# A change to a kernel

A Trainium2 kernel in raw Bass. Each change is traced through the code before it is run; then its result is given, and at the end why.

## The inputs

From the reference program:

~~~python
kernel_name = 'mk_decoder_preln_d1_seqx_r2_2d5325'
~~~

The reference program's inputs, by name, type and shape:

~~~text
x: float32 [4, 2048, 512]
ctx_1024: float32 [4, 128, 512]
mask_BxS2_bf1: bool [4, 128]
L0_attn_qkv_w: float32 [1536, 512]
L0_attn_qkv_b: float32 [1536]
L0_attn_out_w: float32 [512, 512]
L0_attn_out_b: float32 [512]
L0_xattn_Wq: float32 [512, 512]
L0_xattn_bq: float32 [512]
L0_xattn_Wk: float32 [512, 512]
L0_xattn_bk: float32 [512]
L0_xattn_Wv: float32 [512, 512]
L0_xattn_bv: float32 [512]
L0_xattn_Wo: float32 [512, 512]
L0_xattn_bo: float32 [512]
L0_ffn_Win: float32 [512, 64]
L0_ffn_bin_: float32 [64]
L0_ffn_W1: float32 [64, 16]
L0_ffn_b1: float32 [64, 16]
L0_ffn_W2: float32 [64, 16]
L0_ffn_b2: float32 [64]
L0_ffn_Wout: float32 [64, 512]
L0_ffn_bout: float32 [512]
~~~

## The kernel

This version passes the check below. Parts that the changes do not touch are left out, as marked.

~~~python
from contextlib import ExitStack
import numpy as np
import concourse.bass as bass
from concourse import mybir
F32 = mybir.dt.float32
F32R = mybir.dt.float32r
F16 = mybir.dt.float16
U8 = mybir.dt.uint8
ALU = mybir.AluOpType
ACT = mybir.ActivationFunctionType
AX = mybir.AxisListType
P = 128
D = 512
DK = D // P
R = 4
S = 2048
H = 16
DH = D // H
C = 128
TILES = S // P
# ... lines 21 to 26 left out
M = 64
INNER = 16
PAIRS = INNER // 2
PASSES = ((0, 0), (0, 1), (1, 0))
def wait(eng, sem, count):
    if isinstance(count, int) and count <= 0:
        return
    eng.wait_ge(sem, count)
def wait_each(eng, *pairs):
    pairs = [(sem, count if isinstance(count, int) else eng.snap(count)) for sem, count in pairs]
    for sem, count in pairs:
        wait(eng, sem, count)
def bcast(ap, n):
    return ap.rearrange("p (a b) -> p a b", b=1).to_broadcast([ap.shape[0], ap.shape[1], n])
# ... lines 41 to 50 left out
        step(j, j % 2)
def is_step(j, n):
    return isinstance(j, int) and j == n
# ... lines 54 to 59 stand in the diff
        def sb(name, shape, dt=F32):
            return stack.enter_context(nc.sbuf_tensor(name, shape, dt))
        def sem(name):
            return stack.enter_context(nc.semaphore(name))
        ident, wqkv = keep["ident"], keep["wqkv"]
        with ExitStack() as early:
            stage_w = [early.enter_context(nc.sbuf_tensor(f"stage_w{h}", [P, DK, D], F32)) for h in range(2)]
        with ExitStack() as early:
            q_first = [early.enter_context(nc.sbuf_tensor(f"q_first{h}", [P, DK, R * P], F32R)) for h in range(2)]
# ... lines 69 to 74 stand in the diff
            wk = [sb0(f"wk{h}", [P, DK, D], F32R) for h in range(2)]
            ctxT = [sb0(f"ctxT{h}", [P, DK, R * C], F32R) for h in range(2)]
            ctx = sb0("ctx", [P, R, D])
            vT = sb0("vT", [P, DK, R * C])
            with ExitStack() as later:
                klo = later.enter_context(nc.sbuf_tensor("klo", [P, DK, R * C], F32R))
            kT = sb0("kT", [P, DK, R * C])
            vparts = sb0("vparts", [P, R, 2, D], F16)
            raw2 = sb0("raw2", [P, DK, D])
            mask = sb0("mask", [P, R * C])
            maskfill = sb0("maskfill", [P, R * C], F32R)
            raw1 = sb0("raw1", [P, DK, D])
            shift = sb0("shift", [P, 3, D])
            mask8 = sb0("mask8", [P, R * C], U8)
        qk = sb("qk", [P, 2, R, D])
        xres = [sb(f"xres{p}", [P, R, D]) for p in range(2)]
        v = sb("v", [P, R, D])
        prod = sb("prod", [P, R, D])
        attn = sb("attn", [P, R, D])
        aT = [[sb(f"aT{b}_{h}", [P, DK, P], F32R) for h in range(2)] for b in range(2)]
# ... lines 95 to 100 left out
        with ExitStack() as early:
# ... lines 102 to 107 left out
        fill = sb("fill", [P, 1])
# ... lines 109 to 123 left out
        ob = [stack.enter_context(nc.psum_tensor(f"ob{i}", [P, 512], F32)) for i in range(2)]
        x_in_sem = [keep["x_in"], sem("x_in1")]
        x1_out = keep["x1_out"]
# ... lines 127 to 129 left out
        res_done = sem("res_done")
        xt_psum, xt_hi, xt_lo = sem("xt_psum"), sem("xt_hi"), sem("xt_lo")
        qkv_psum, qkv_sb = sem("qkv_psum"), sem("qkv_sb")
        qk_mul, qk_sum, top_done, sub_done, exp_done, tot_done, rcp_done, prob_done = (
            sem("qk_mul"), sem("qk_sum"), sem("top_done"), sem("sub_done"), sem("exp_done"), sem("tot_done"),
            sem("rcp_done"), sem("prob_done"))
        pv_mul, pv_half, attn_dve = sem("pv_mul"), sem("pv_half"), sem("attn_dve")
        pool_step, attn_pool = sem("pool_step"), sem("attn_pool")
        at_psum, at_hi, at_lo = sem("at_psum"), sem("at_hi"), sem("at_lo")
        out_psum, x1_done = sem("out_psum"), sem("x1_done")
# ... lines 140 to 142 left out
        p_hi, p_lo = sem("w_hi"), sem("w_lo")
# ... lines 144 to 155 left out
        first = [(w_in["wv"], wv[0][:, :, :], wv[1][:, :, :]), (w_in["wk"], wk[0][:, :, :], wk[1][:, :, :]),
# ... lines 157 to 162 left out
        st_out = keep["st_out"]
        in_bq, last_stats = sem("in_bq"), sem("last_stats")
        x0m_done, x0n_done, x0_psum, x0_hi, x0_lo = (sem(f"x0_{n}") for n in ("m", "n", "psum", "hi", "lo"))
# ... lines 166 to 168 left out
        w_hi, w_lo = sem("cw_hi"), sem("cw_lo")
# ... lines 170 to 183 left out
        def _(sp):
            def rows(j):
                return bass.ds(j * P, P) if isinstance(j, int) else bass.ds(sp.snap(j * P), P)
            def load_piece(n):
                wait(sp, p_lo, FREED[n])
                sp.dma_start(raw[SLOT[n]][:, :, :],
                             first[n][0].rearrange("(k p) n -> p k n", p=P)).then_inc(in_raw[SLOT[n]], 16)
            def store_ctx():
                sp.wait_ge(mask_rows, 1)
                sp.dma_start(scratch["mask"].rearrange("r p c -> p r c"),
                             maskfill[:, :].rearrange("p (r c) -> p r c", c=C).bitcast(F32)).then_inc(m_out, 16)
# ... lines 195 to 207 left out
            sp.dma_start(shift[:, :, :].rearrange("p c n -> p (c n)"),
                         b_in["bqkv"].rearrange("(o n) -> o n", o=1).to_broadcast([P, 3 * D])).then_inc(in_bias, 16)
            sp.dma_start(w_first[:, :, :].rearrange("p c n -> p (c n)"),
                         w_in["wqkv"][0:1, :].to_broadcast([P, 3 * D])).then_inc(in_bias, 16)
# ... lines 212 to 214 left out
            sp.dma_start(bout[:, :], b_in["bout"].rearrange("(o n) -> o n", o=1).to_broadcast([P, D])
                         ).then_inc(in_bout, 16)
            def step(j, p):
# ... lines 218 to 222 left out
                if has(j, 2):
                    at = rows(j + 2)
                    wait_each(sp, (xn_done, R * (j + 1)), (res_done, j + 1))
                    sp.dma_start(x[p][:, :, :],
                                 x_in[:, at, :].rearrange("t p d -> p t d")).then_inc(x_in_sem[p], 16)
                if is_step(j, TILES - 1):
# ... lines 229 to 233 left out
                    sp.wait_ge(res_done, TILES - 1)
                    for q in range(2):
                        sp.wait_ge(x1_out[q], 16 * (R // 2))
                        sp.wait_ge(st_out[q], 16 * (R // 2))
                    sp.dma_start(x[0][:, :, :],
                                 x1_dram[0, 0:R * P, :].rearrange("(t p) d -> p t d", p=P)).then_inc(keep["x1_in"], 16)
                    sp.dma_start(keep["st"][:, :, :],
                                 st_dram[0, 0:R * P, :].rearrange("(t p) c -> p t c", p=P)).then_inc(keep["x1_in"], 16)
# ... lines 242 to 247 stand in the diff
                    sp.dma_start(x1_dram[:, at, :].rearrange("t p d -> p t d"),
                                 xres[1 - p][:, :, :]).then_inc(x1_out[1 - p], 16)
                if has(j, -2):
                    at = rows(j - 2)
# ... lines 252 to 254 left out
                    sp.dma_start(st_dram[:, at, :].rearrange("t p c -> p t c"), st[p][:, :, :]).then_inc(st_out[p], 16)
            run_self_steps(sp, step)
        @block.gpsimd
        def _(pool):
            def weigh(a, t):
# ... lines 260 to 262 left out
                wait(pool, at_psum, R * (a - 1) + t + 1)
                for s in (0, 2):
# ... lines 265 to 271 left out
                    dst = attn[:, t, :] if s == 0 else prod_pool[:, 0, :]
                    nc.gpsimd.tensor_tensor(dst, prod_pool[:, 0, :], prod_pool[:, 1, :],
                                            ALU.add).then_inc(pool_step, 1)
                pool.wait_ge(pool_step, base + 4)
                nc.gpsimd.tensor_tensor(attn[:, t, :], attn[:, t, :], prod_pool[:, 0, :],
                                        ALU.add).then_inc(attn_pool, 1)
                pool.wait_ge(attn_pool, 2 * a + t - 1)
            def step(j, p):
# ... lines 280 to 299 left out
                if has(j):
                    wait(pool, ssq_done, R * (j - 1))
                    if isinstance(j, int):
                        wait(pool, x1_out[p], 16 * (j // 2))
                    else:
                        wait(pool, x1_out[p], 8 * (j - p))
# ... lines 306 to 308 left out
                    last.then_inc(res_done, 1)
            def first_norm():
                pool.wait_ge(keep["x1_in"], 32)
                pool.wait_ge(res_done, TILES)
                pool.wait_ge(xn_done, R * TILES)
                for i in range(R):
                    nc.gpsimd.tensor_tensor(x[1][:, i, :], x[0][:, i, :], keep["st"][:, i, 0:1].to_broadcast([P, D]),
                                            ALU.add).then_inc(x0m_done, 1)
# ... lines 317 to 335 left out
        def _(pe):
# ... lines 337 to 355 left out
            def transpose_row(bank, src, t):
                for k in range(DK):
                    last = nc.tensor.transpose(tb[bank][:, k * P:(k + 1) * P], src[:, t, k * P:(k + 1) * P],
                                               ident[:, :])
                return last
            def step(j, p):
                def turn_free(n):
                    kind, t = TB_TURNS[n - 2] if n >= 2 else TB_TURNS[n + 6]
                    at = j if n >= 2 else j - 1
                    if kind == "a":
                        wait(pe, at_lo, R * (at - 1) + t + 1) if has(at, -1) else None
                    else:
                        wait(pe, xt_lo, R * (at + 1) + t + 1) if has(at, 1) and not is_step(at, -2) else None
                def attn_T(t):
                    if not has(j, -1):
                        return
                    a = j - 1
                    if t < 2:
                        wait(pe, attn_dve, 2 * a + t + 1)
                    else:
                        wait(pe, attn_pool, 2 * a + t - 1)
                    n = TB_TURNS.index(("a", t))
                    turn_free(n)
                    transpose_row(n % 2, attn, t).then_inc(at_psum, 1)
# ... lines 380 to 388 left out
                if is_step(j, -1):
# ... lines 390 to 394 left out
                    xn_T(2)
                    key_products(2)
                    xn_T(3)
# ... lines 398 to 403 stand in the diff
                    for k in range(DK):
                        last = nc.tensor.transpose(qb[i][:, k * P:(k + 1) * P], x[1][:, i, k * P:(k + 1) * P], ident[:, :])
                    last.then_inc(x0_psum, 1)
                def first_queries(m):
                    pe.wait_ge(x0_lo, R)
                    pe.wait_ge(w_lo, 1)
# ... lines 410 to 417 left out
                if is_step(j, TILES):
                    for i in range(R):
                        first_norm_T(i)
# ... lines 421 to 432 stand in the diff
                for t in range(R):
                    products(j, p, R + t)
                    xn_T(t)
                attn_T(0)
                products(j, p, 8)
                attn_T(1)
                output_projection(j, 0)
                products(j, p, 9)
                attn_T(2)
                output_projection(j, 1)
                products(j, p, 10)
                attn_T(3)
                output_projection(j, 2)
                products(j, p, 11)
                output_projection(j, 3)
            def output_projection(j, t):
                if not has(j, -1):
                    return
                a_ = j - 1
                if is_step(j, 1) and t == 0:
                    pe.wait_ge(p_lo, 6)
                wait(pe, at_lo, R * a_ + t + 1)
                wait(pe, x1_done, R * a_ + t - 1)
                n = 0
                for k in range(DK):
                    for a, b in PASSES:
                        last = nc.tensor.matmul(ob[t % 2][:, :], aT[t % 2][a][:, k, :],
                                                wout[b][:, k, :], start=(n == 0), stop=(n == 11))
                        n += 1
                last.then_inc(out_psum, 1)
# ... lines 463 to 499 left out
        def _(act):
            def step(j, p):
                def a_hi(t):
# ... lines 503 to 505 left out
                    wait(act, at_psum, R * a + t + 1)
                    wait(act, out_psum, R * a + t - 1)
# ... lines 508 to 518 left out
                def take(g):
# ... lines 520 to 522 left out
                    if g == 0:
                        wait(act, qk_sum, R * j)
                    if g == 2 * R:
                        wait(act, attn_pool, 2 * j)
                        wait(act, attn_dve, 2 * j)
                    wait(act, qkv_psum, N_QKV * j + g + 1)
                    dst = v[:, t, :] if c == 2 else qk[:, c, t, :]
                    nc.scalar.activation(dst, qb[g % 4][:, :], ACT.Copy,
                                         scale=SCALE if c == 0 else 1.0).then_inc(qkv_sb, 1)
                def first_hi(n):
# ... lines 533 to 535 left out
                    nc.scalar.activation(first[n][1], raw[SLOT[n]][:, :, :], ACT.Copy).then_inc(p_hi, 1)
                def split_hi(n, k=None):
                    loads, (whi, _), staging = pieces[n]
                    act.wait_ge(in_w[n], 16 * len(loads))
                    act.wait_ge(qkv_psum, N_QKV * (TILES - 1) + R * min(n + 1, 3))
                    if n == 1:
                        nc.scalar.activation(whi[:, k, :], staging[:, k, :], ACT.Copy,
                                             scale=keep["vscale"][:, k:k + 1]).then_inc(w_hi, 1)
                    else:
                        nc.scalar.activation(whi, staging[:, :, :], ACT.Copy).then_inc(w_hi, 1)
# ... lines 546 to 551 left out
                def first_norm_hi(i):
                    act.wait_ge(x0_psum, i + 1)
                    nc.scalar.activation(xT[1][0][:, :, i * P:(i + 1) * P], qb[i][:, :], ACT.Copy).then_inc(x0_hi, 1)
# ... lines 555 to 561 stand in the diff
                    if not has(j, -2):
                        return
                    b = j - 2
                    wait(act, x1_done, R * b + t + 1)
                    wait(act, var1_done, b)
                    nc.scalar.activation(unused[:, t, :], xres[p][:, t, :], ACT.Copy,
                                         accum_out=sum1[:, t:t + 1]).then_inc(sum1_done, 1)
                def x1_mean():
# ... lines 570 to 573 left out
                    if isinstance(j, int):
                        wait(act, st_out[p], 16 * (b // 2))
                    else:
                        wait(act, st_out[p], 8 * (b - p))
                    nc.scalar.activation(st[p][:, :, 0], sum1[:, :], ACT.Copy, scale=-1.0 / D).then_inc(mean1_done, 1)
                def x1_square(t):
# ... lines 580 to 583 left out
                    nc.scalar.activation(unused[:, t, :], xres[p][:, t, :], ACT.Square, bias=st[p][:, t, 0:1],
# ... lines 585 to 598 left out
                if is_step(j, TILES):
# ... lines 600 to 609 left out
                    x1_square(2)
                    x1_square(3)
                    x1_variance()
# ... lines 613 to 620 stand in the diff
                    return
                if is_step(j, TILES + 1):
                    return
# ... lines 624 to 659 left out
                if is_step(j, -1):
                    first_hi(3)
                    for r in range(R):
                        act.wait_ge(v_trans, r + 1)
                        nc.scalar.activation(vparts[:, r, 0, :], (tb + ob)[r][:, :], ACT.Copy).then_inc(v_h, 1)
# ... lines 665 to 679 left out
            for i, name in enumerate(("bk", "bv")):
                act.dma_start(bkv[:, i, :], b_in[name]).then_inc(in_bkv, 16)
            act.dma_start(keep["bq"][:, :], b_in["bq"]).then_inc(in_bq, 16)
            run_self_steps(act, step)
        @block.vector
        def _(dve):
            def step(j, p):
                a = j - 1
                def score_mul(t):
# ... lines 689 to 692 left out
                    wait(dve, qk_sum, R * j + t)
                    wait(dve, attn_dve, 2 * j)
                    nc.vector.tensor_tensor(prod[:, 0:n, :], qk[:, 1, 0:n, :],
                                            qk[:, 0, t:t + 1, :].to_broadcast([P, n, D]), ALU.mult).then_inc(qk_mul, 1)
                def score_sum(t):
# ... lines 698 to 701 left out
                    nc.vector.tensor_reduce(logit[:, t, 0:n, :].rearrange("p s h -> p (s h)"),
                                            prod[:, 0:n, :].rearrange("p s (h d) -> p (s h) d", d=DH),
                                            AX.X, ALU.add).then_inc(qk_sum, 1)
                def stats_of(n, ahead):
                    wait_x(dve, j, p, ahead)
# ... lines 707 to 710 left out
                def variance_of(n):
# ... lines 712 to 716 left out
                    nc.vector.tensor_scalar(vare[:, :], mv[:, :, 1], EPS, None, ALU.add).then_inc(var_done, 1)
# ... lines 718 to 724 left out
                def softmax_top():
                    if not has(j):
                        return
                    wait(dve, qk_sum, R * (j + 1))
# ... lines 729 to 731 left out
                    wait(dve, attn_pool, 2 * j)
                    nc.vector.tensor_tensor(prob[:, :, :, :], logit[:, :, :, :],
                                            top[:, :, :].rearrange("p t (o h) -> p t o h", o=1)
                                            .to_broadcast([P, R, R, H]), ALU.subtract).then_inc(sub_done, 1)
                def softmax_norm():
# ... lines 737 to 739 left out
                    nc.vector.tensor_reduce(total[:, :, :], prob[:, :, :, :].rearrange("p t s h -> p t h s"),
                                            AX.X, ALU.add).then_inc(tot_done, 1)
# ... lines 742 to 744 left out
                    nc.vector.tensor_tensor(prob[:, :, :, :], prob[:, :, :, :],
                                            total[:, :, :].rearrange("p t (o h) -> p t o h", o=1)
                                            .to_broadcast([P, R, R, H]), ALU.mult).then_inc(prob_done, 1)
                def weigh_mul(t):
                    if not has(j, -1):
                        return
                    wait(dve, prob_done, a + 1)
                    wait(dve, qkv_sb, N_QKV * (a + 1))
                    wait(dve, attn_dve, 2 * a + t)
                    nc.vector.tensor_tensor(prod[:, :, :].rearrange("p s (h d) -> p (s h) d", d=DH),
                                            v[:, :, :].rearrange("p s (h d) -> p (s h) d", d=DH),
                                            bcast(prob[:, t, :, :].rearrange("p s h -> p (s h)"), DH),
                                            ALU.mult).then_inc(pv_mul, 1)
                def weigh_sum(t):
                    if not has(j, -1):
                        return
                    wait(dve, pv_mul, 2 * a + t + 1)
                    nc.vector.tensor_tensor(prod[:, 0:2, :], prod[:, 0:2, :], prod[:, 2:4, :],
                                            ALU.add).then_inc(pv_half, 1)
                    wait(dve, pv_half, 2 * a + t + 1)
                    wait(dve, at_psum, R * (a - 1) + t + 1)
                    nc.vector.tensor_tensor(attn[:, t, :], prod[:, 0, :], prod[:, 1, :],
                                            ALU.add).then_inc(attn_dve, 1)
                def a_lo(t):
                    if not has(j, -1):
                        return
                    wait(dve, at_hi, R * a + t + 1)
                    nc.vector.tensor_tensor(aT[t % 2][1][:, :, :].rearrange("p k n -> p (k n)"),
                                            tb[TB_TURNS.index(("a", t)) % 2][:, :],
                                            aT[t % 2][0][:, :, :].rearrange("p k n -> p (k n)").bitcast(F32),
                                            ALU.subtract).then_inc(at_lo, 1)
# ... lines 776 to 784 left out
                def take_x1(t):
                    if not has(j, -1):
                        return
                    wait(dve, out_psum, R * a + t + 1)
                    wait(dve, res_done, a + 1)
                    nc.vector.tensor_tensor(xres[1 - p][:, t, :], ob[t % 2][:, :], xres[1 - p][:, t, :],
                                            ALU.add).then_inc(x1_done, 1)
                def split_lo(n, k=None):
                    _, (whi, wlo), staging = pieces[n]
                    if n == 1:
                        dve.wait_ge(w_hi, 1 + k + 1)
                        nc.vector.scalar_tensor_tensor(out=wlo[:, k, :], in0=staging[:, k, :],
                                                       scalar=keep["vscale"][:, k:k + 1],
                                                       in1=whi[:, k, :].bitcast(F32),
                                                       op0=ALU.mult, op1=ALU.subtract).then_inc(w_lo, 1)
                    else:
                        dve.wait_ge(w_hi, 1 if n == 0 else DK + n)
                        nc.vector.tensor_tensor(wlo, staging[:, :, :], whi.bitcast(F32), ALU.subtract).then_inc(w_lo, 1)
# ... lines 803 to 806 left out
                                            xT[1][0][:, :, tok].bitcast(F32), ALU.subtract).then_inc(x0_lo, 1)
                def first_queries_lo(m):
                    dve.wait_ge(q0_hi, m + 1)
# ... lines 810 to 820 stand in the diff
                    dve.wait_ge(st_out[1 - p], 16 * (TILES // 2 - 1))
                    nc.vector.tensor_scalar(st[1 - p][:, :, 0], mv[:, :, 0], -1.0, None, ALU.mult).then_inc(mean1_done, 1)
                    dve.wait_ge(rstd1_done, TILES - 1)
                    nc.vector.tensor_scalar(vare1[:, :], mv[:, :, 1], EPS, None, ALU.add).then_inc(var1_done, 1)
                def first_lo(n):
                    dve.wait_ge(p_hi, n + 1)
                    nc.vector.tensor_tensor(first[n][2], raw[SLOT[n]][:, :, :], first[n][1].bitcast(F32),
# ... lines 828 to 840 left out
                if is_step(j, TILES):
                    softmax_norm()
                    for i in range(R):
# ... lines 844 to 868 stand in the diff
                if is_step(j, TILES + 1):
                    return
                softmax_norm()
# ... lines 872 to 878 left out
                weigh_mul(0)
                weigh_sum(0)
                weigh_mul(1)
                weigh_sum(1)
# ... lines 883 to 892 left out
                if is_step(j, TILES - 1):
                    split_lo(0)
# ... lines 895 to 902 left out
                a_lo(0)
                score_mul(2)
                a_lo(1)
                score_sum(2)
                take_x1(0)
                score_mul(3)
                a_lo(2)
                take_x1(1)
                score_sum(3)
                a_lo(3)
# ... lines 913 to 915 left out
                if has(j, 2):
                    stats_of(j + 2, 2)
# ... lines 918 to 926 stand in the diff
                nc.vector.tensor_scalar(mask[:, :], mask8[:, :], -1.0, 1.0, ALU.mult, ALU.add).then_inc(mask_inv, 1)
                dve.wait_ge(mask_inv, 1)
                nc.vector.tensor_scalar(maskfill[:, :], mask[:, :], fill[:, 0:1], None, ALU.mult).then_inc(mask_rows, 1)
                dve.wait_ge(mask_rows, 1)
                nc.vector.tensor_scalar(mask[:, :], mask8[:, :], SCALE, None, ALU.mult).then_inc(mask_f, 1)
# ... lines 932 to 942 left out
            def keys():
                dve.wait_ge(in_bkv, 32)
                for m in range(DK):
                    dve.wait_ge(k_prod, m + 1)
                    nc.vector.scalar_tensor_tensor(out=kT[:, m, :], in0=qb[m][:, :], scalar=bkv[:, 0, m:m + 1], in1=mask[:, :],
                                                   op0=ALU.add, op1=ALU.mult).then_inc(k_masked, 1)
# ... lines 949 to 953 left out
            def values():
                for r in range(R):
                    dve.wait_ge(v_h, r + 1)
                    nc.vector.tensor_tensor(vparts[:, r, 1, :], (tb + ob)[r][:, :], vparts[:, r, 0, :], ALU.subtract).then_inc(v_l, 1)
            nc.vector.memset(fill[:, :], 0.0).then_inc(fill_ready, 1)
# ... lines 959 to 993 left out
def active(j, kind, i):
    shift = {"pv": -(i == 0), "aT": -(i < 2), "wo": -(i < 2), "x2T": -(i < 3), "pT": 0,
# ... lines 996 to 1000 left out
ENDING = [(END, "pT", 14), (END, "pT", 15), (TILES, "aT", 0), (END, "x2T", 3), (TILES, "pv", 0), (TILES, "wo", 0),
# ... lines 1002 to 1005 left out
PLACE = {turn: n for n, turn in enumerate(RING)}
# ... lines 1007 to 1010 left out
def bank_before(j, turn):
    at = PLACE[(j, *turn)] - 4
    if at < 0:
# ... lines 1014 to 1019 stand in the diff
            return stack.enter_context(nc.sbuf_tensor(name, shape, dt))
        def sem(name):
            return stack.enter_context(nc.semaphore(name))
        ident, vscale = keep["ident"], keep["vscale"]
        wq, wo, win, wf = keep["wq"], keep["wo"], keep["win"], keep["wf"]
# ... lines 1025 to 1042 stand in the diff
        prob = sb("prob_c", [P, H, C])
        pT = [sb(f"pT{h}", [C, H, P], F16) for h in range(2)]
        attn = sb("attn_c", [P, D])
# ... lines 1046 to 1056 left out
                                     (("stats", [P, 6]), ("mv", [P, 2]), ("vare", [P, 1]), ("rstd", [P, 1])))
        sc = [stack.enter_context(nc.psum_tensor(f"sc{m}", [P, 512], F32)) for m in range(4)]
        ring = [stack.enter_context(nc.psum_tensor(f"ring{i}", [P, 512], F32)) for i in range(4)]
# ... lines 1060 to 1069 stand in the diff
        scored, topped, exped, summed = sem("scored"), sem("topped"), sem("exped"), sem("summed")
# ... lines 1071 to 1096 stand in the diff
            def tokens(first, count):
                first = first if isinstance(first, int) else sp.snap(first)
                return bass.ds(first, count)
# ... lines 1100 to 1103 left out
            def step(j, p):
                if has(j, 1):
                    at = tokens((j + 1) * (R * P), R * P)
                    wait(sp, xn_done, R * j)
                    wait(sp, res_done, R * (j + 1))
# ... lines 1109 to 1111 left out
                    store(j - 1, 1 - p, 3)
                for t in range(R - 1):
                    if active(j, "out", t):
# ... lines 1115 to 1126 stand in the diff
                for t in range(R):
                    sp.wait_ge(stored[p][t], 16 * (TILES // 2))
        @block.gpsimd
        def _(pool):
            def step(j, p):
                def norm(i):
                    over = 4 * j + i + 1
                    wait(pool, psum["xT"], over - 4)
                    nc.gpsimd.tensor_tensor(xn[:, i, :], x1[:, i, :], st[:, i, 0:1].to_broadcast([P, D]),
                                            ALU.add).then_inc(xm_done, 1)
                    wait(pool, xm_done, over)
                    nc.gpsimd.tensor_tensor(xn[:, i, :], xn[:, i, :], st[:, i, 1:2].to_broadcast([P, D]),
                                            ALU.mult).then_inc(xn_done, 1)
                def residual(i, j=j):
                    wait(pool, taken["wo"], 4 * (j - 1) + i + 1)
                    nc.gpsimd.tensor_tensor(xr[(j + 1) % 2][:, i, :], x1[:, i, :], bo[:, :], ALU.add).then_inc(res_done, 1)
                def norm2(j, t):
# ... lines 1144 to 1152 left out
                    else:
                        wait(pool, psum["x2T"], over - 2)
                        nc.gpsimd.tensor_tensor(at, x2[pp][:, tt, :], mv2[:, 0:1].to_broadcast([P, D]),
                                                ALU.subtract).then_inc(x2m_done, 1)
                        wait(pool, x2m_done, over)
                        wait(pool, rstd2_done, over)
                        nc.gpsimd.tensor_tensor(at, at, rstd2[:, 0:1].to_broadcast([P, D]), ALU.mult).then_inc(xn2_done, 1)
# ... lines 1160 to 1165 stand in the diff
                    wait(pool, x1_in, 32 * (j + 2))
                    norm(0)
                    norm(1)
# ... lines 1169 to 1186 left out
        def _(pe):
# ... lines 1188 to 1201 left out
            def step(j, p):
                def scores(t):
# ... lines 1204 to 1206 left out
                    if t == 0:
                        wait(pe, taken["q"], 4 * j)
                        wait(pe, k_in, 32 * (j + 1))
                        wait(pe, relu_done, PAIRS * (j - 1))
                    wait(pe, exped, 16 * j + 4 * t)
                    for i in range(4):
                        part = slice(DH * i, DH * (i + 1))
# ... lines 1214 to 1216 left out
                    for n, (a, b) in enumerate(PASSES):
                        for m in range(DK):
                            for i in range(4):
                                part = slice(DH * i, DH * (i + 1))
# ... lines 1221 to 1223 left out
                                if done:
                                    last.then_inc(scored, 1)
                def prob_T(i):
# ... lines 1227 to 1230 left out
                    dst = bank(j, ("pT", i))
                    for h in range(4):
                        last = nc.tensor.transpose(dst[:, h * P:(h + 1) * P], prob[:, 4 * g + h, :], ident[:, :])
                    last.then_inc(psum["pT"], 1)
                def attn_T(t, j=j):
                    if not active(j, "aT", t):
                        return
                    wait(pe, taken["pv"], TURNS_OVER["aT"](j, t))
                    transpose_tile(bank(j, ("aT", t)), attn).then_inc(psum["aT"], 1)
                def ffn_out(t, j=j):
# ... lines 1241 to 1245 left out
                    dst = bank(j, ("out", t))
                    product(dst[:, :], [([gT[0][:, cols], gT[1][:, cols]],
                                         [wf[0][:, :, :], wf[1][:, :, :]])]).then_inc(psum["out"], 1)
                def out_proj(t, j=j):
# ... lines 1250 to 1252 left out
                    dst = bank(j, ("wo", t))
                    product(dst[:, :], [([aT[0][:, k, :], aT[1][:, k, :]], [wo[0][:, k, :], wo[1][:, k, :]])
                                        for k in range(DK)]).then_inc(psum["wo"], 1)
                def norm_T(i):
# ... lines 1257 to 1259 left out
                    transpose_tile(bank(j, ("xT", i)), xn[:, i, :]).then_inc(psum["xT"], 1)
                def values(t, j=j):
# ... lines 1262 to 1266 left out
                    if t == 1:
                        pe.wait_ge(v_in[pp], 16 * (j // 2 + 1))
                    dst = bank(j, ("pv", t))
# ... lines 1270 to 1274 left out
                    last.then_inc(psum["pv"], 1)
                def norm2_T(t, j=j):
# ... lines 1277 to 1279 left out
                    transpose_tile(bank(j, ("x2T", t)), xn2[:, TURNS_OVER["x2T"](j, t) % 2, :]).then_inc(psum["x2T"], 1)
# ... lines 1281 to 1290 left out
                def queries(m):
# ... lines 1292 to 1295 left out
                    dst = bank(j, ("q", m))
# ... lines 1297 to 1361 left out
        def _(act):
# ... lines 1363 to 1476 left out
        def _(dve):
# ... lines 1478 to 1481 left out
            def step(j, p):
# ... lines 1483 to 1552 left out
                def statistics(t, j=j):
# ... lines 1554 to 1563 left out
                    nc.vector.tensor_scalar(vare2[:, :], mv2[:, 1:2], EPS, None, ALU.add).then_inc(var2_done, 1)
                def normalise(t, j=j):
# ... lines 1566 to 1569 left out
                    wait(dve, taken["pv"], over - 1)
                    nc.vector.reciprocal(rtotal[:, :], total[:, (t - 1) % 2, :]).then_inc(summed, 1)
                    wait(dve, summed, over)
                    wait(dve, psum["pv"], over)
                    wait(dve, psum["aT"], over - 1)
                    nc.vector.tensor_tensor(attn[:, :].rearrange("p (h d) -> p h d", d=DH),
                                            ring[bank_of(j, ("pv", t))][:, :].rearrange("p (h d) -> p h d", d=DH),
                                            bcast(rtotal[:, :], DH), ALU.mult).then_inc(taken["pv"], 1)
# ... lines 1578 to 1647 left out
                if is_step(j, 0):
                    dve.wait_ge(in_small, 16 * len(small))
                    dve.wait_ge(consts, 1)
                    nc.vector.scalar_tensor_tensor(out=hinge[:, 1, :], in0=hinge[:, 0, :], scalar=bin_[:, 0:1],
                                                   in1=hinge[:, 1, :], op0=ALU.mult, op1=ALU.add).then_inc(hinge_ready, 1)
                for m in range(DK):
# ... lines 1654 to 1658 left out
                    if has(j, 1):
                        wait(dve, hi["q"], TURNS_OVER["q"](j, m))
                        nc.vector.scalar_tensor_tensor(out=q[1][:, m, :], in0=ring[bank_of(j, ("q", m))][:, :],
                                                       scalar=bq[:, m:m + 1], in1=q[0][:, m, :].bitcast(F32),
                                                       op0=ALU.add, op1=ALU.subtract).then_inc(taken["q"], 1)
            nc.vector.memset(b2[M:2 * M, :], 0.0).then_inc(consts, 1)
            run_steps(dve, step)
def build_program(nc, x, ctx, mask, w, b, out, debug_x1=None):
    x1_dram = debug_x1 if debug_x1 is not None else nc.dram_tensor("x1_scratch", [R, S, D], F32).ap()
    st_dram = nc.dram_tensor("st_scratch", [R, S, 2], F32).ap()
    scratch = {"k": nc.dram_tensor("k_scratch", [R, P, 2, DK, C], F32).ap(),
               "v": nc.dram_tensor("v_scratch", [R, C, 2, D], F16).ap(),
               "mask": nc.dram_tensor("mask_scratch", [R, P, C], F32).ap()}
    with ExitStack() as stack:
        def sb(name, shape, dt=F32):
            return stack.enter_context(nc.sbuf_tensor(name, shape, dt))
        keep = {"ident": sb("ident", [P, P]), "vscale": sb("vscale", [P, DK])}
        keep["x_tile"] = sb("x_tile0", [P, R, D])
# ... lines 1677 to 1683 stand in the diff
        keep["wqkv"] = [sb(f"wqkv{h}", [P, DK, 3 * D], F32R) for h in range(2)]
        for name, first, width in (("wq", 0, D), ("wo", D, D), ("win", 2 * D, 2 * M), ("wf", 2 * D + 2 * M, P)):
            keep[name] = [part[:, :, first:first + width] for part in keep["wqkv"]]
        first_block(nc, x, ctx, mask, x1_dram, st_dram, w, b, scratch, keep)
        if debug_x1 is None:
            cross_block(nc, x1_dram, st_dram, scratch, w, b, out, keep)
def kernel(**inputs):
# ... lines 1691 to 1694 left out
    def dram(name, array):
        arrays[name] = np.ascontiguousarray(array)
        return nc.dram_tensor(name, arrays[name].shape, mybir.dt.from_np(arrays[name].dtype),
# ... lines 1698 to 1704 left out
    b = {name: dram(f"in_{name}", given[key]) for name, key in (
        ("bqkv", "L0_attn_qkv_b"), ("bout", "L0_attn_out_b"), ("bo", "L0_xattn_bo"), ("bf", "L0_ffn_bout"))}
    for name, key in (("bk", "L0_xattn_bk"), ("bv", "L0_xattn_bv"), ("bq", "L0_xattn_bq")):
        b[name] = dram(f"in_{name}", given[key].reshape(DK, P).T)
    for name, key in (("bin", "L0_ffn_bin_"), ("b2", "L0_ffn_b2")):
        b[name] = dram(f"in_{name}", given[key].reshape(M, 1))
# ... lines 1711 to 1714 left out
    mask = dram("in_mask", given["mask_BxS2_bf1"].view(np.uint8))
# ... lines 1716 to 1718 left out
~~~

## The check

Each version is built for the chip and then run in the instruction-level simulator with its race detector on. The run must end, and the outputs must be finite and agree with the reference within bounds. A version can fail by a data race, a semaphore race, a deadlock, NaN or inf, wrong values, a read of memory that it has not written, or a refusal by the build. The simulator fills memory that was never written with NaN and refuses most reads of bytes that still belong to an earlier tile.

## Change 1, to the kernel above

~~~diff
--- before.py
+++ after.py
@@ -54,6 +54,7 @@
 def has(j, shift=0):
     return not isinstance(j, int) or 0 <= j + shift < TILES
 STAGES = 3
+LAST_ROWS = (0, 2, 1, 3)
 TB_TURNS = [("x", 0), ("x", 1), ("x", 2), ("x", 3), ("a", 0), ("a", 1), ("a", 2), ("a", 3)]
 def first_block(nc, x_in, ctx_in, mask_in, x1_dram, st_dram, w_in, b_in, scratch, keep):
     with ExitStack() as stack:
@@ -69,6 +70,9 @@
         keep["q"] = q_first
         xT = [[sb(f"xT0_{h}", [P, DK, R * P], F32R) for h in range(2)]]
         bout = sb("bout", [P, D])
+        with ExitStack() as early:
+            ahead = keep["ahead"] = {name: early.enter_context(nc.sbuf_tensor(name, shape, dt))
+                                     for name, shape, dt in CROSS_SMALL}
         with ExitStack() as early:
             def sb0(name, shape, dt=F32):
                 return early.enter_context(nc.sbuf_tensor(name, shape, dt))
@@ -242,6 +246,11 @@
                     for n in (2, 3):
                         for dst, part in pieces[n][0]:
                             sp.dma_start(dst, part).then_inc(in_w[n], 16)
+                if is_step(j, TILES):
+                    sp.wait_ge(qk_sum, R * TILES)
+                    load_rows(sp, 0, scratch, ahead, keep["k_in"], keep["v_in"], 0)
+                    for dst, part in small_loads(ahead, b_in):
+                        sp.dma_start(dst, part).then_inc(keep["in_small"], 16)
                 if has(j, -1):
                     at = rows(j - 1)
                     wait(sp, x1_done, R * j)
@@ -398,6 +407,17 @@
                     key_products(3)
                     value_back()
                     return
+                def last_attn_T(n):
+                    a, t = TILES - 1, LAST_ROWS[n]
+                    if t < 2:
+                        pe.wait_ge(attn_dve, 2 * a + t + 1)
+                    else:
+                        pe.wait_ge(attn_pool, 2 * a + t - 1)
+                    if n < 2:
+                        pe.wait_ge(at_lo, R * (a - 1) + n + 3)
+                    else:
+                        pe.wait_ge(at_lo, R * a + n - 1)
+                    transpose_row(n % 2, attn, t).then_inc(at_psum, 1)
                 def first_norm_T(i):
                     pe.wait_ge(x0n_done, i + 1)
                     pe.wait_ge(qkv_sb, N_QKV * (TILES - 1) + 2 * R + i + 1)
@@ -421,12 +441,15 @@
                     first_queries(0)
                     first_queries(1)
                     first_queries(2)
-                    attn_T(0)
+                    last_attn_T(0)
                     first_queries(3)
+                    last_attn_T(1)
                     output_projection(j, 0)
-                    for t in range(1, R):
-                        attn_T(t)
-                        output_projection(j, t)
+                    last_attn_T(2)
+                    output_projection(j, 1)
+                    last_attn_T(3)
+                    output_projection(j, 2)
+                    output_projection(j, 3)
                     return
                 for g in range(4):
                     products(j, p, g)
@@ -555,7 +578,8 @@
                 def first_queries_hi(m):
                     act.wait_ge(in_bq, 16)
                     act.wait_ge(q0_psum, m + 1)
-                    act.wait_ge(w_lo, 1 + DK)
+                    act.wait_ge(w_lo, 1)
+                    act.wait_ge(w_hi, 1 + DK)
                     nc.scalar.activation(q_first[0][:, m, :], qb[m][:, :], ACT.Identity,
                                          bias=keep["bq"][:, m:m + 1]).then_inc(q0_hi, 1)
                 def x1_sum(t):
@@ -613,8 +637,8 @@
                     first_queries_hi(1)
                     split_hi(2)
                     first_queries_hi(2)
+                    split_hi(3)
                     a_hi(0)
-                    split_hi(3)
                     first_queries_hi(3)
                     for t in range(1, R):
                         a_hi(t)
@@ -810,11 +834,18 @@
                     nc.vector.scalar_tensor_tensor(out=q_first[1][:, m, :], in0=qb[m][:, :], scalar=keep["bq"][:, m:m + 1],
                                                    in1=q_first[0][:, m, :].bitcast(F32),
                                                    op0=ALU.add, op1=ALU.subtract).then_inc(q0_lo, 1)
-                def last_stats_of(t):
-                    dve.wait_ge(x1_done, R * a + t + 1)
+                def take_last(n):
+                    t = LAST_ROWS[n]
+                    dve.wait_ge(out_psum, R * a + n + 1)
+                    dve.wait_ge(res_done, a + 1)
+                    nc.vector.tensor_tensor(xres[1 - p][:, t, :], ob[n % 2][:, :], xres[1 - p][:, t, :],
+                                            ALU.add).then_inc(x1_done, 1)
+                def last_stats_of(n):
+                    t = LAST_ROWS[n]
+                    dve.wait_ge(x1_done, R * a + n + 1)
                     dve.wait_ge(var_done, TILES)
                     nc.vector.bn_stats(stats[:, t, :], xres[1 - p][:, t, :]).then_inc(last_stats, 1)
-                    dve.wait_ge(last_stats, 2 * t + 1)
+                    dve.wait_ge(last_stats, 2 * n + 1)
                     nc.vector.bn_aggr(mv[:, t, :], stats[:, t, :]).then_inc(last_stats, 1)
                 def last_variance():
                     dve.wait_ge(last_stats, 2 * R)
@@ -844,25 +875,29 @@
                         first_norm_lo(i)
                     weigh_mul(0)
                     weigh_sum(0)
+                    a_lo(0)
+                    weigh_mul(1)
+                    a_lo(1)
+                    weigh_sum(1)
+                    split_lo(1, 0)
+                    take_last(0)
+                    a_lo(2)
+                    last_stats_of(0)
+                    split_lo(1, 1)
+                    take_last(1)
+                    split_lo(1, 2)
+                    a_lo(3)
+                    last_stats_of(1)
+                    split_lo(1, 3)
                     first_queries_lo(0)
-                    weigh_mul(1)
-                    a_lo(0)
-                    weigh_sum(1)
+                    take_last(2)
                     first_queries_lo(1)
+                    last_stats_of(2)
                     first_queries_lo(2)
-                    take_x1(0)
-                    last_stats_of(0)
-                    a_lo(1)
                     first_queries_lo(3)
                     split_lo(2)
                     split_lo(3)
-                    take_x1(1)
-                    a_lo(2)
-                    last_stats_of(1)
-                    take_x1(2)
-                    a_lo(3)
-                    last_stats_of(2)
-                    take_x1(3)
+                    take_last(3)
                     last_stats_of(3)
                     last_variance()
                     return
@@ -918,9 +953,6 @@
                 take_x1(2)
                 if has(j, 2):
                     variance_of(j + 2)
-                if is_step(j, TILES - 1):
-                    for k in range(DK):
-                        split_lo(1, k)
                 take_x1(3)
             def mask_tiles():
                 dve.wait_ge(in_mask, 16)
@@ -1014,6 +1046,24 @@
         return None
     step, kind, i = RING[at]
     return kind, TURNS_OVER[kind](step, i)
+CROSS_SMALL = [("kt", [P, 2, DK, C], F32R), ("fillrows", [P, C], F32R), ("v_c", [C, 2, 2, D], F16),
+               ("bo", [P, D], F32), ("bf", [P, D], F32), ("hinge", [P, 3, PAIRS], F32), ("bin", [P, 1], F32),
+               ("b2", [P, 1], F32)]
+def load_rows(sp, row, scratch, ahead, k_in, v_in, p):
+    sp.dma_start(ahead["kt"][:, :, :, :].bitcast(F32),
+                 scratch["k"].rearrange("r p a m c -> (r p) a m c")[row * P:(row + 1) * P, :, :, :]).then_inc(k_in, 16)
+    sp.dma_start(ahead["fillrows"][:, :].bitcast(F32),
+                 scratch["mask"].rearrange("r p c -> (r p) c")[row * P:(row + 1) * P, :]).then_inc(k_in, 16)
+    sp.dma_start(ahead["v_c"][:, p, :, :],
+                 scratch["v"].rearrange("r c a n -> (r c) a n")[row * P:(row + 1) * P, :, :]).then_inc(v_in[p], 16)
+def small_loads(ahead, b_in):
+    pairs = [(ahead["bo"][:, :], b_in["bo"].rearrange("(o n) -> o n", o=1).to_broadcast([P, D])),
+             (ahead["bf"][:, :], b_in["bf"].rearrange("(o n) -> o n", o=1).to_broadcast([P, D])),
+             (ahead["bin"][0:M, :], b_in["bin"]), (ahead["bin"][M:2 * M, :], b_in["bin"]),
+             (ahead["b2"][0:M, :], b_in["b2"])]
+    pairs += [(ahead["hinge"][M * z:M * z + M, n, :], b_in[name][z]) for n, name in enumerate(("w1", "b1", "w2"))
+              for z in range(2)]
+    return pairs
 def cross_block(nc, x1_dram, st_dram, scratch, w_in, b_in, out, keep):
     with ExitStack() as stack:
         def sb(name, shape, dt=F32):
@@ -1025,18 +1075,15 @@
         q = keep["q"]
         for h in range(2):
             sb(f"q_place{h}", [P, DK, 4 * P])
-        bo = sb("bo", [P, D])
+        ahead = keep["ahead"]
+        sb("bout_place", [P, D])
+        for name, shape, dt in CROSS_SMALL:
+            sb(f"{name}_place", shape, dt)
+        kt, fill, v, bo, bf, hinge, bin_, b2 = (ahead[name] for name, _, _ in CROSS_SMALL)
         xr = [sb(f"xr{p}", [P, R, D]) for p in range(2)]
         x2 = [sb(f"x2_{p}", [P, R, D]) for p in range(2)]
-        bf = sb("bf", [P, D])
         bq = keep["bq"]
-        bin_ = sb("bin", [P, 1])
-        hinge = sb("hinge", [P, 3, PAIRS])
-        b2 = sb("b2", [P, 1])
         ones = sb("ones", [P, P], F32R)
-        kt = sb("kt", [P, 2, DK, C], F32R)
-        fill = sb("fillrows", [P, C], F32R)
-        v = sb("v_c", [C, 2, 2, D], F16)
         x1, st = keep["x_tile"], keep["st"]
         xn = sb("xn_c", [P, R, D])
         xT = [sb(f"xT_c{h}", [P, DK, 4 * P], F32R) for h in range(2)]
@@ -1060,10 +1107,10 @@
         psum = {k: sem(f"psum_{k}") for k in TURNS_OVER}
         taken = {k: sem(f"taken_{k}") for k in TURNS_OVER}
         hi = {k: sem(f"hi_{k}") for k in ("xT", "x2T", "aT", "pT", "q")}
-        in_small = sem("in_small")
+        in_small = keep["in_small"]
         consts, k_zero = sem("c_consts"), sem("k_zero")
         x1_in = keep["x1_in"]
-        k_in, v_in = sem("k_in"), [sem("v_in0"), sem("v_in1")]
+        k_in, v_in = keep["k_in"], keep["v_in"]
         xm_done, xn_done, res_done = (sem(f"c_{n}") for n in ("xm", "xn", "res"))
         bn2_done, mv2_done, var2_done, rstd2_done, x2m_done, xn2_done, bf_added = (
             sem(f"c_{n}") for n in ("bn2", "mv2", "var2", "rstd2", "x2m", "xn2", "bf_added"))
@@ -1071,26 +1118,14 @@
         relu_done, hinged, g_hi, g_lo = sem("relu_done"), sem("hinged"), sem("g_hi"), sem("g_lo")
         hinge_ready = sem("hinge_ready")
         stored = [[sem(f"stored{p}_{t}") for t in range(R)] for p in range(2)]
-        small = [(bo[:, :], b_in["bo"].rearrange("(o n) -> o n", o=1).to_broadcast([P, D])),
-                 (bf[:, :], b_in["bf"].rearrange("(o n) -> o n", o=1).to_broadcast([P, D])),
-                 (bin_[0:M, :], b_in["bin"]), (bin_[M:2 * M, :], b_in["bin"]),
-                 (b2[0:M, :], b_in["b2"])]
-        small += [(hinge[M * z:M * z + M, n, :], b_in[name][z]) for n, name in enumerate(("w1", "b1", "w2"))
-                  for z in range(2)]
+        small = small_loads(ahead, b_in)
         block = stack.enter_context(nc.Block())
         @block.sync
         def _(sp):
             def load_ctx(j, p):
-                row = j // 4
-                rows = [row * P]
-                rows = rows if isinstance(j, int) else [sp.snap(first) for first in rows]
-                wait_each(sp, (scored, 16 * j), (psum["pv"], 4 * (j - 1)))
-                sp.dma_start(kt[:, :, :, :].bitcast(F32), k_flat[bass.ds(rows[0], P), :, :, :]).then_inc(k_in, 16)
-                sp.dma_start(fill[:, :].bitcast(F32), mask_flat[bass.ds(rows[0], P), :]).then_inc(k_in, 16)
-                sp.dma_start(v[:, p, :, :], v_flat[bass.ds(rows[0], P), :, :]).then_inc(v_in[p], 16)
-            k_flat = scratch["k"].rearrange("r p a m c -> (r p) a m c")
-            mask_flat = scratch["mask"].rearrange("r p c -> (r p) c")
-            v_flat = scratch["v"].rearrange("r c a n -> (r c) a n")
+                wait(sp, scored, 16 * j)
+                wait(sp, psum["pv"], 4 * (j - 1))
+                load_rows(sp, j // 4, scratch, ahead, k_in, v_in, p)
             x1_flat = x1_dram.rearrange("r s d -> (r s) d")
             st_flat = st_dram.rearrange("r s c -> (r s) c")
             out_flat = out.rearrange("r s d -> (r s) d")
@@ -1115,12 +1150,9 @@
                         store(j, p, t)
                 if has(j, 1):
                     load_ctx(j + 1, 1 - p)
-            load_ctx(0, 0)
             for p in range(2):
                 sp.wait_ge(keep["x1_out"][p], 16 * (TILES // 2))
                 sp.wait_ge(keep["st_out"][p], 16 * (TILES // 2))
-            for dst, part in small:
-                sp.dma_start(dst, part).then_inc(in_small, 16)
             run_steps(sp, step, TILES + 1)
             store(TILES + 1, 1, 3)
             for p in range(2):
@@ -1160,6 +1192,8 @@
                     nc.gpsimd.tensor_tensor(x2[pp][:, tt, :], x2[pp][:, tt, :], bf[:, :], ALU.add).then_inc(bf_added, 1)
                 if is_step(j, 0):
                     pool.wait_ge(in_small, 16 * len(small))
+                    for q_ in range(2):
+                        pool.wait_ge(keep["x1_out"][q_], 16 * (TILES // 2))
                     for i in range(R):
                         residual(i, -1)
                 if has(j, 1):
@@ -1677,7 +1711,9 @@
         keep["st"] = sb("st_c", [P, R, 2])
         keep["st_self"] = [sb(f"st{p}", [P, R, 2]) for p in range(2)]
         keep["bq"] = sb("bq", [P, DK])
-        for name in ("x1_out", "st_out"):
+        for name in ("in_small", "k_in"):
+            keep[name] = stack.enter_context(nc.semaphore(name))
+        for name in ("x1_out", "st_out", "v_in"):
             keep[name] = [stack.enter_context(nc.semaphore(f"{name}{p}")) for p in range(2)]
         keep["x_in"] = stack.enter_context(nc.semaphore("x_in0"))
         keep["x1_in"] = stack.enter_context(nc.semaphore("x1_in"))
~~~

### Trace

1. The diff in order.
 - `LAST_ROWS = (0, 2, 1, 3)`.
 - `ahead` is allocated after `bout` and released at once, so its bytes are reused.
 - SP at step 16 waits `qk_sum` 64, loads context row 0 and the small tensors.
 - PE gets `last_attn_T` and a new issue order.
 - ACT's `first_queries_hi` waits `w_lo` 1 and `w_hi` 5 in place of `w_lo` 5; `split_hi(3)` moves before `a_hi(0)`.
 - DVE gets `take_last`, a reordered last step, and `split_lo(1, k)` moves from step 15 to 16.
 - `load_rows` and `small_loads` become shared functions.
 - The cross block gets placeholders, kept semaphores, no `load_ctx(0, 0)`, and a Pool wait on `x1_out`.

2. Addresses in the first block, from base B after the kept tensors. `stage_w0/1` take 2 x 8192 bytes and are released; `q_first0/1` take the same bytes and are released; `xT0_0/1` take them again. `bout` is B+16384 to 18432. `ahead`: kt 4096, fillrows 512, v_c 4096, bo 2048, bf 2048, hinge 96, bin 4, b2 4, in sum 12904, so B+18432 to 31336, not counting padding. The `sb0` group and afterwards `qk` (2 x 4 x 512 x 4 = 16384) start at B+18432. So `ahead` lies wholly inside `qk`, ending before B+34816. Any padding applies to both lists alike.

3. Do the cross block's placeholders cover those bytes? `q_place0/1` give 16384, `bout_place` 2048, then the CROSS_SMALL list in the same order and shapes. kt starts at B+18432 again. Nothing else of the cross block can land on them.

4. Is `qk` dead when SP writes it? The readers are `score_mul(t)`; each `score_sum` follows its multiplication and increments `qk_sum`. Step 0 ends at 4, step 7 at 32, step 15 at 64, which `softmax_top` confirms with `R * (j + 1)`. `sp.wait_ge(qk_sum, R * TILES)` is 64, after the last `score_mul(3)`. ACT's `take` writes of `qk` precede those reads. Where `unused` lives is left out, so an alias there cannot be tested.

5. Are the scratch stores in DRAM complete by then? Their completion waits are left out. The old load in the cross block had no such wait either, so some first-block instruction holds it. Of the sources, klo and vparts lie under `attn` and `aT`, rewritten from step 1 on, hence a wait early in the block reaches `qk_sum` 64 through the engines. The printed lines show no contrary order.

6. PE's last step, a = 15. n=0: row 0, `attn_dve` 31, `at_lo` 4*14+3 = 59, bank 0, last used by ("a",2) of step 15. n=1: row 2, `attn_pool` 31, `at_lo` 60, bank 1. n=2: row 1, `attn_dve` 32, `at_lo` 61, bank 0. n=3: row 3, `attn_pool` 32, `at_lo` 62, bank 1. ACT's `a_hi(n)` waits `at_psum` 60+n+1, and `a_lo(n)` reads `tb[(4+n) % 2]`, which is n % 2. The bank and position agree, although the row is permuted.

7. Projection n reads `aT[n % 2]` and writes `ob[n % 2]`; `take_last(n)` waits `out_psum` 60+n+1, reads `ob[n % 2]` and adds into row `LAST_ROWS[n]`. `last_stats_of(n)` waits `x1_done` 60+n+1 and `last_stats` 1, 3, 5, 7 with row-indexed statistics. All four rows are covered, and SP's store waits 64.

8. Does the new order lock? DVE: weigh row 0; `a_lo(0)` needs transposition 0, which needs only row 0 and `a_hi(0)`. Ahead of `a_hi(0)` ACT needs query products 0 to 2, issued by PE before transposition 0. `a_lo(1)` comes before `weigh_sum(1)`: transposition 1 uses Pool's row 2, so DVE's row 1 is not needed. ACT's `first_queries_hi(3)` needs product 3, issued before transposition 1. After `weigh_sum(1)`, `take_last(0)` needs projection 0 (`at_lo` 61). `a_lo(2)` needs transposition 2 (`attn_dve` 32, now given) and `out_psum` 61. `take_last(1)` needs projection 1: `at_lo` 62, `x1_done` 60. `a_lo(3)` needs transposition 3 and `out_psum` 62. Projection 2: `at_lo` 63, `x1_done` 61. Projection 3: `at_lo` 64, `x1_done` 62. Each is already given. Pool's inner waits are partly left out; of the printed ones, that on `at_psum` concerns the earlier tile and the others Pool's own steps.

9. Weights: may `q_first[0]` be written while `split_lo(1, k)` is pending? It lies over `stage_w0` only. `w_lo` 1 covers piece 0's DVE read and, since `split_lo(0)` waited `w_hi` 1, ACT's own read too. The table of pieces is left out; with piece 1 in `stage_w1` this is sound. `q_first[1]` is written by `first_queries_lo(0)`, placed after `split_lo(1, 3)`, which waited `w_hi` 5, so ACT's reads of `stage_w1` are over too. On VectorE this is a write after reads, of row 0 next to a read of row 3; row 0's own read, in `split_lo(1, 0)`, is covered by DVE's wait on `x1_done` 61 in `last_stats_of(0)`.

10. Could `w_hi` 5 block ACT on itself? The old `w_lo` 5 needed all of `split_hi(1, k)` first, so these stand earlier. `w_lo` order is piece 0, piece 1 fourfold, 2, 3; `split_lo(2)` waits `w_hi` 6, `split_lo(3)` 7. SP's loads of pieces 2 and 3 follow printed waits without `w_lo`; the five lines before those are left out.

11. Cross block: `in_small` no longer implies that the x1 stores are complete. Not counting padding, xr now spans B+31336 to 47720 and x2 to 64104; `xres1` is B+43008 to 51200, the source of the last store. Pool writes xr first, after the added waits of 128 on both `x1_out`, 8 stores per parity times 16. x2 is built from xr, behind `res_done`. `ones` lies over `prod`, which no DMA uses. `memset(b2[M:2*M])` is disjoint from the load of `b2[0:M]`.

12. Counts: 5+6 = 11 small loads, 176 in both blocks. `k_in` 32 and `v_in[0]` 16 come from the early load; later ones add as before. `row = j // 4` feeds plain slices; the same `run_steps` drives DVE, whose `bank_of(j, ...)` looks j up in a table, so j is an integer. The growth is 2048 bytes after `v_c`; the full total cannot be formed and the change is small.

13. Weighing: no printed line gives a fault. The riskiest access is the early DMA into kt and its neighbours inside `qk`, closed by `sp.wait_ge(qk_sum, R * TILES)`; next the reuse of `xres1`, closed by Pool's `x1_out` wait. The remaining doubt is the left-out staging table, `unused` and the scratch waits. The forecast is that the version passes.

Verdict before the run: it passes the check (chance of passing: 77 in 100).

### Result

The version passed the check. It also gave the right result on a Trainium2 chip.

## Why change 1 passed

A near version read memory that it had not written, or went out of bounds:

~~~text
RuntimeError: Attempt to read data for sbuf tensor stage_w1 (id: 16) accessed memory that's potentially conflicting with
  - q_first1 (line 69, 
~~~

From that version to this one:

~~~diff
--- before.py
+++ after.py
@@ -876,24 +876,24 @@
                     weigh_mul(0)
                     weigh_sum(0)
-                    first_queries_lo(0)
                     a_lo(0)
                     weigh_mul(1)
                     a_lo(1)
                     weigh_sum(1)
-                    first_queries_lo(1)
+                    split_lo(1, 0)
                     take_last(0)
-                    first_queries_lo(2)
                     a_lo(2)
                     last_stats_of(0)
-                    split_lo(1, 0)
+                    split_lo(1, 1)
                     take_last(1)
-                    first_queries_lo(3)
-                    split_lo(1, 1)
+                    split_lo(1, 2)
                     a_lo(3)
                     last_stats_of(1)
-                    split_lo(1, 2)
+                    split_lo(1, 3)
+                    first_queries_lo(0)
                     take_last(2)
-                    split_lo(1, 3)
+                    first_queries_lo(1)
                     last_stats_of(2)
+                    first_queries_lo(2)
+                    first_queries_lo(3)
                     split_lo(2)
                     split_lo(3)
~~~

`q_first1` occupies the bytes of `stage_w1`: each is the second of two [P, DK, D]-sized F32 or F32R buffers opened at the same place and released. The easiest break is a write of `q_first[1]` while `split_lo(1, k)` still reads its staging.

Before the change those reads ran at step `TILES - 1`, and ACT also waited `w_lo, 1 + DK`. The change moves the reads into step `TILES` and drops that wait. What remains is the order on DVE, with its own waits on `x1_done` in `last_stats_of` between the read of each row and the write of the same row: `split_lo(1, 3)` stands directly before `first_queries_lo(0)`, the first write of `q_first[1]`. `split_lo(1, 3)` waits `w_hi` 5, so ACT's reads are over too.

The near version issued `first_queries_lo(0)` before `split_lo(1, 0)`. Its message reports a read of `stage_w1` conflicting with `q_first1`. The instruction is not named; `split_lo(1, 0)` is likely. The message also shows that `stage_w1` was still being read then, likely as piece 1's staging, whose table is left out.

The deciding rule, last read before first overwrite, follows from the code's allocations. That a wait on a later DVE increment covers DVE's earlier reads rests on the Trainium skill's TensorE page (ACT/DVE strict FIFO). On the ACT side, `q_first[0]` lies over `stage_w0`; `w_lo` 1 covers it if piece 0 is staged there, which the left-out table would show.

The trace in hindsight. Step 9 decided it: it names both overlays and closes the second by the place of `first_queries_lo(0)` after `split_lo(1, 3)`. The final ranking put `qk` first, while the near version broke at `stage_w1`.

Step 9 assumed piece 1 in `stage_w1`; the near message supports that. Step 5 inferred the waits on the scratch stores, step 4 left `unused` open, and steps 8 and 10 rested partly on left-out waits. The pass, with the race detector on, found no fault in these. The chip run gave the right result, which does not by itself prove every ordering.

To carry over. When reads of a staging buffer move later and a wait that covered them is dropped, find every buffer allocated over the same bytes and check that its first write follows the last moved read, and that a wait or an explicit drain covers the reads of the bytes it overwrites, on each engine that writes it.
